# A change to a kernel

A Trainium2 kernel in raw Bass. Each change is traced through the code before it is run; then its result is given, and at the end why.

## The inputs

From the reference program:

~~~python
kernel_name = 'mk_dlrm_tower_d1_rec_r8_c6c21e'
~~~

The reference program's inputs, by name, type and shape:

~~~text
dense_ctx: float32 [2048, 16]
ids: int32 [2048, 39]
tbl_0: float32 [125000, 16]
tbl_1: float32 [1250, 16]
tbl_2: float32 [125000, 16]
tbl_3: float32 [12500, 16]
tbl_4: float32 [12500, 16]
tbl_5: float32 [1000, 16]
tbl_6: float32 [12500, 16]
tbl_7: float32 [12500, 16]
tbl_8: float32 [125000, 16]
tbl_9: float32 [12500, 16]
tbl_10: float32 [125000, 16]
tbl_11: float32 [1000, 16]
tbl_12: float32 [12500, 16]
tbl_13: float32 [1000, 16]
tbl_14: float32 [1250, 16]
tbl_15: float32 [1250, 16]
tbl_16: float32 [1000, 16]
tbl_17: float32 [1250, 16]
tbl_18: float32 [1000, 16]
tbl_19: float32 [1000, 16]
tbl_20: float32 [125000, 16]
tbl_21: float32 [1250, 16]
tbl_22: float32 [12500, 16]
tbl_23: float32 [125000, 16]
tbl_24: float32 [1000, 16]
tbl_25: float32 [12500, 16]
tbl_26: float32 [1000, 16]
tbl_27: float32 [1250, 16]
tbl_28: float32 [1250, 16]
tbl_29: float32 [1000, 16]
tbl_30: float32 [1250, 16]
tbl_31: float32 [1250, 16]
tbl_32: float32 [125000, 16]
tbl_33: float32 [125000, 16]
tbl_34: float32 [1250, 16]
tbl_35: float32 [1250, 16]
tbl_36: float32 [125000, 16]
tbl_37: float32 [12500, 16]
tbl_38: float32 [1250, 16]
W_top1: float32 [272, 512]
b_top1: float32 [512]
W_top2: float32 [512, 256]
b_top2: float32 [256]
W_top3: float32 [256, 1]
L0_rec_W1: float32 [128, 39, 39]
L0_rec_b1: float32 [128]
L0_rec_W2: float32 [128, 128, 39]
L0_rec_b2: float32 [128]
~~~

## The kernel

This version passes the check below.

~~~python
import concourse.bass as bass
from concourse import mybir
from contextlib import ExitStack
BATCH = 2048
FIELDS = 39
DIM = 16
S1 = 128
S2 = 128
DENSE = 16
H1 = 512
H2 = 256
P = 128
TILES = BATCH // P
QUARTERS = 4
QDIMS = DIM // QUARTERS
QCOLS = QDIMS * P
SLABS = QUARTERS * QDIMS
SHIFTS = FIELDS // 2 + 1
PAIRS = SHIFTS * FIELDS
CHUNK_SHIFTS = 3
CHUNKS = -(-SHIFTS // CHUNK_SHIFTS)
CHUNK = CHUNK_SHIFTS * FIELDS
SPREADS = SHIFTS + CHUNK_SHIFTS
XFIELDS = 2 * FIELDS
GROUP = 4
GROUPS = -(-FIELDS // GROUP)
GROUP_OF = [list(range(GROUP * g, min(GROUP * g + GROUP, FIELDS))) for g in range(GROUPS)]
BANKS = 5
A_GROUPS = list(range(0, GROUPS, 2))
D_GROUPS = list(range(1, GROUPS, 2))
NA = len(A_GROUPS)
D_TERMS = sum(len(GROUP_OF[g]) for g in D_GROUPS)
D_UPTO = {g: sum(len(GROUP_OF[x]) for x in D_GROUPS if x <= g) for g in D_GROUPS}
POOL_ADDS = NA - 1
LANES = GROUP + 2
FOLDS = 5
SLOTS = 4
FIELDS_AT = (2, 3)
TURN_AT = (2, 6)
KEEP_AT = (2, 8)
PAIRS_AT = {(1, 7): (2, 0), (2, 1): (2, 1), (2, 5): (2, 2), (2, 9): (2, 3),
            (3, 3): (2, 4), (3, 7): (2, 5), (0, 3): (1, 6)}
USE_AT = {(2, 3): (2, 0), (2, 8): (2, 1), (3, 3): (2, 2), (3, 8): (2, 3),
          (0, 2): (1, 4), (0, 7): (1, 5), (1, 2): (1, 6)}
HEAD_CHUNKS = 4
X1_AT = (1, 4)
SPLIT_AT = (3, 5)
FOLD_AT = {(0, 5): 0, (1, 1): 1, (1, 3): 2, (1, 5): 3, (2, 1): 4}
P1_AT = (2, 7)
P2_AT = (3, 9)
AHEAD = 3
GATHER_SLAB = 6
FIRST_TABLES = 26
LAST_SLAB = 5
LAST_TABLES = FIELDS - FIRST_TABLES
LATE_SLABS = SLABS - GATHER_SLAB
def pair_rows():
    return [(m, (m + k) % FIELDS) for k in range(SHIFTS) for m in range(FIELDS)]
def chunk_shifts(c):
    return range(CHUNK_SHIFTS * c, min(CHUNK_SHIFTS * (c + 1), SHIFTS))
def chunk_size(c):
    return FIELDS * len(chunk_shifts(c))
def dlrm_tower(nc, dense_t, ids, tables, w1_a, w1_b, b1, w2_t, b2, wt1, bt1, wt2, bt2, wt3, out):
    f32 = mybir.dt.float32
    f32r = mybir.dt.float32r
    i32 = mybir.dt.int32
    ALU = mybir.AluOpType
    ACT = mybir.ActivationFunctionType
    AX = mybir.AxisListType
    ctx = ExitStack()
    with ctx:
        def sb(name, shape, dt=f32):
            return ctx.enter_context(nc.sbuf_tensor(name, shape, dt))
        def sem(name):
            return ctx.enter_context(nc.semaphore(name))
        ids_all = sb("ids_all", [P, TILES + 1, FIELDS], i32)
        idx = sb("idx", [P, FIELDS], i32)
        rows = sb("rows", [P, FIELDS, DIM])
        fields = sb("fields", [P, XFIELDS, DIM])
        act_fields = sb("act_fields", [P, NA, GROUP * DIM])
        dve_fields = sb("dve_fields", [P, FIELDS, DIM])
        fields_t = sb("fields_t", [XFIELDS, 2, QCOLS])
        one = sb("one", [P, 2, QCOLS])
        other = sb("other", [P, 2, CHUNKS, QCOLS])
        pairs = sb("pairs", [CHUNK, CHUNKS, QCOLS])
        w1 = sb("w1", [CHUNK, CHUNKS, S1])
        w2_high = sb("w2_high", [P, FIELDS * S2], f32r)
        w2_low = sb("w2_low", [P, FIELDS * S2], f32r)
        x1_full = sb("x1_full", [P, QCOLS])
        x1_high = sb("x1_high", [P, 2, QCOLS], f32r)
        x1_low = sb("x1_low", [P, 2, QCOLS], f32r)
        scaled = sb("scaled", [P, 2, NA, GROUP * S2])
        lanes = sb("lanes", [P, 2, QDIMS, LANES * S2])
        folded = sb("folded", [P, QDIMS, 3 * S2])
        relu_sum = sb("relu_sum", [P, QDIMS, S2])
        p1_part = sb("p1_part", [P, QUARTERS, P])
        p1_t = sb("p1_t", [P, BATCH])
        p2 = sb("p2", [P, TILES, S2])
        dense_sb = sb("dense_sb", [DENSE, BATCH])
        wt1_sb = sb("wt1_sb", [P, 2, H1])
        wt1_dense = sb("wt1_dense", [DENSE, H1])
        wt2_sb = sb("wt2_sb", [P, H1 // P, H2])
        wt3_sb = sb("wt3_sb", [P, H2 // P])
        b1_sb = sb("b1_sb", [P, 1])
        b2_rows = sb("b2_rows", [P, S2])
        bt1_sb = sb("bt1_sb", [P, H1 // P])
        bt2_sb = sb("bt2_sb", [P, H2 // P])
        ident = sb("ident", [P, P])
        w2_raw = other[:].rearrange("p a c n -> p (a c n)")[:, 0:FIELDS * S2]
        h1_sb = other[:].rearrange("p a c n -> p (a c n)")[:, 0:2 * (H1 // P) * QCOLS]
        h1_sb = h1_sb.rearrange("p (a c n) -> p a c n", a=2, n=QCOLS)
        after = scaled[:].rearrange("p a g n -> p (a g n)")
        w1_other = after[0:CHUNK, 0:CHUNKS * S1].rearrange("p (c s) -> p c s", s=S1)
        p2_t = after[:, 0:BATCH]
        h2_sb = after[:, BATCH:BATCH + 2 * (H2 // P) * QCOLS].rearrange("p (a c n) -> p a c n", a=2, n=QCOLS)
        y_row = lanes[:].rearrange("p a d n -> p (a d n)")[0:1, 0:BATCH]
        parts = ctx.enter_context(nc.psum_tensor("parts", [P, BANKS, 512], f32))
        turned = ctx.enter_context(nc.psum_tensor("turned", [P, 2, 512], f32))
        x1_sum = ctx.enter_context(nc.psum_tensor("x1_sum", [P, 512], f32))
        ids_loaded = sem("ids_loaded")
        w1_loaded = sem("w1_loaded")
        w2_loaded = sem("w2_loaded")
        top_loaded = sem("top_loaded")
        ident_cleared = sem("ident_cleared")
        ident_made = sem("ident_made")
        w1_made = sem("w1_made")
        w2_high_made = sem("w2_high_made")
        w2_low_made = sem("w2_low_made")
        idx_copied = sem("idx_copied")
        gathered = sem("gathered")
        fields_copied = sem("fields_copied")
        act_fields_copied = sem("act_fields_copied")
        dve_fields_copied = sem("dve_fields_copied")
        fields_turned = sem("fields_turned")
        fields_t_kept = sem("fields_t_kept")
        spread = [sem(f"spread_{p}") for p in range(2)]
        pairs_made = sem("pairs_made")
        pairs_used = sem("pairs_used")
        x1_full_kept = sem("x1_full_kept")
        x1_high_kept = sem("x1_high_kept")
        x1_low_kept = sem("x1_low_kept")
        p1_part_made = sem("p1_part_made")
        p1_made = sem("p1_made")
        parts_made = sem("parts_made")
        parts_scaled = sem("parts_scaled")
        terms_added = sem("terms_added")
        pool_added = sem("pool_added")
        fold_step = sem("fold_step")
        p2_made = sem("p2_made")
        p2_turned = sem("p2_turned")
        p2_kept = sem("p2_kept")
        h1_made = sem("h1_made")
        h1_kept = sem("h1_kept")
        h2_made = sem("h2_made")
        h2_kept = sem("h2_kept")
        y_made = sem("y_made")
        y_kept = sem("y_kept")
        stored = sem("stored")
        TOP_LOADS = 9
        C1, C2 = H1 // P, H2 // P
        BLOCKS = BATCH // QCOLS
        block = ctx.enter_context(nc.Block())
        @block.sync
        def _(sp):
            sp.dma_start(ids_all[:, 0:1, :], ids[0:P, :].rearrange("(t p) f -> p t f", p=P)).then_inc(ids_loaded, 16)
            sp.dma_start(ids_all[:, 1:TILES, :],
                         ids[P:BATCH, :].rearrange("(t p) f -> p t f", p=P)).then_inc(ids_loaded, 16)
            sp.dma_start(ids_all[:, TILES:TILES + 1, :],
                         ids[0:P, :].rearrange("(t p) f -> p t f", p=P)).then_inc(ids_loaded, 16)
            sp.dma_start(w2_raw, w2_t).then_inc(w2_loaded, 16)
            sp.dma_start(b2_rows[:], bass.AP(tensor=b2.tensor, offset=b2.offset,
                                             ap=[[0, P], [1, S2]])).then_inc(top_loaded, 16)
            sp.dma_start(w1[:], w1_a).then_inc(w1_loaded, 16)
            sp.dma_start(w1_other, w1_b).then_inc(w1_loaded, 16)
            sp.dma_start(b1_sb[:], b1).then_inc(top_loaded, 16)
            sp.dma_start(wt1_sb[:], wt1[0:2 * P, :].rearrange("(c p) n -> p c n", p=P)).then_inc(top_loaded, 16)
            sp.dma_start(wt1_dense[:], wt1[2 * P:2 * P + DENSE, :]).then_inc(top_loaded, 16)
            sp.dma_start(wt2_sb[:], wt2.rearrange("(c p) n -> p c n", p=P)).then_inc(top_loaded, 16)
            sp.dma_start(wt3_sb[:], wt3).then_inc(top_loaded, 16)
            sp.dma_start(bt1_sb[:], bt1).then_inc(top_loaded, 16)
            sp.dma_start(bt2_sb[:], bt2).then_inc(top_loaded, 16)
            sp.dma_start(dense_sb[:], dense_t).then_inc(top_loaded, 16)
            def spread_fields(t, q, head=False):
                sp.wait_ge(fields_t_kept, t * QUARTERS + (q + 1))
                if head:
                    sp.wait_ge(w2_low_made, 1)
                p = q % 2
                for i in range(CHUNK_SHIFTS):
                    sp.dma_start(one[FIELDS * i:FIELDS * (i + 1), p, :], fields_t[0:FIELDS, p, :]).then_inc(spread[p], 16)
                for c in range(CHUNKS):
                    for i, k in enumerate(chunk_shifts(c)):
                        sp.dma_start(other[FIELDS * i:FIELDS * (i + 1), p, c, :],
                                     fields_t[k:k + FIELDS, p, :]).then_inc(spread[p], 16)
            for quarter in range(AHEAD):
                spread_fields(0, quarter, head=quarter == 0)
            def tile(t, last=False):
                for q in range(QUARTERS):
                    if not (last and q + AHEAD >= QUARTERS):
                        spread_fields(t + (q + AHEAD) // QUARTERS, (q + AHEAD) % QUARTERS)
            with sp.Fori(0, TILES - 1) as t:
                tile(t)
            tile(TILES - 1, last=True)
            sp.wait_ge(y_kept, BLOCKS)
            sp.dma_start(out, y_row).then_inc(stored, 16)
            sp.wait_ge(stored, 16)
        @block.gpsimd
        def _(pool):
            def gather(f, rows_of):
                nc.gpsimd.indirect_dma_start(
                    out=rows[:, f, :], out_offset=None, in_=tables[f],
                    in_offset=bass.IndirectOffsetOnAxis(ap=rows_of[:, f:f + 1], axis=0),
                ).then_inc(gathered, 16)
            pool.wait_ge(ids_loaded, 3 * 16)
            nc.gpsimd.tensor_copy(idx[:], ids_all[:, 0, :]).then_inc(idx_copied, 1)
            pool.wait_ge(idx_copied, 1)
            for f in range(FIELDS):
                gather(f, idx)
            nc.gpsimd.memset(ident[:], 0.0).then_inc(ident_cleared, 1)
            pool.wait_ge(ident_cleared, 1)
            nc.gpsimd.affine_select(out=ident[:], in_=ident[:], compare_op=ALU.not_equal, fill=1.0, base=0,
                                    pattern=[[-1, P]], channel_multiplier=1).then_inc(ident_made, 1)
            pool.wait_ge(gathered, 16 * FIELDS)
            nc.gpsimd.tensor_copy(idx[:], ids_all[:, 1, :]).then_inc(idx_copied, 1)
            pool.wait_ge(idx_copied, 2)
            pool.wait_ge(fields_copied, 2)
            for f in range(FIRST_TABLES):
                gather(f, idx)
            def tile(t, first=False, last=False):
                for q in range(QUARTERS):
                    for d in range(QDIMS):
                        i = QDIMS * q + d
                        n = t * SLABS + i
                        into = lanes[:, q % 2, d, 0:GROUP * S2]
                        if i == GATHER_SLAB and not last:
                            pool.wait_ge(gathered, (t + 2) * (16 * FIELDS))
                            nc.gpsimd.tensor_copy(idx[:].unsqueeze(1), ids_all[:, bass.ds(t + 2, 1), :]).then_inc(idx_copied, 1)
                            pool.wait_ge(idx_copied, t + 3)
                            pool.wait_ge(fields_copied, (t + 2) * 2)
                        if not (first and q < 2):
                            pool.wait_ge(fold_step, t * (FOLDS * QUARTERS) + (FOLDS * (q - 2) + 2))
                        for a in range(1, NA):
                            pool.wait_ge(parts_scaled, n * NA + (a + 1))
                            if a > 1:
                                pool.wait_ge(pool_added, n * POOL_ADDS + (a - 1))
                            nc.gpsimd.tensor_tensor(
                                out=into, in0=scaled[:, d % 2, 0, :] if a == 1 else into,
                                in1=scaled[:, d % 2, a, :], op=ALU.add).then_inc(pool_added, 1)
                        if i < LAST_SLAB and not last:
                            for f in range(FIRST_TABLES + LAST_TABLES * i // LAST_SLAB,
                                           FIRST_TABLES + LAST_TABLES * (i + 1) // LAST_SLAB):
                                gather(f, idx)
                        if i >= GATHER_SLAB and not last:
                            j = i - GATHER_SLAB
                            for f in range(FIRST_TABLES * j // LATE_SLABS, FIRST_TABLES * (j + 1) // LATE_SLABS):
                                gather(f, idx)
            tile(0, first=True)
            with pool.Fori(1, TILES - 1) as t:
                tile(t)
            tile(TILES - 1, last=True)
            pool.wait_ge(gathered, TILES * 16 * FIELDS + 16 * FIRST_TABLES)
        @block.scalar
        def _(act):
            def keep_fields_t(t, q, nth=None):
                act.wait_ge(fields_turned, t * QUARTERS + (q + 1))
                if nth not in (0, 1):
                    act.wait_ge(spread[q % 2], t * (16 * SPREADS * QUARTERS // 2) + 16 * SPREADS * (q // 2))
                    act.wait_ge(pairs_made, t * (QUARTERS * CHUNKS) + CHUNKS * (q - 1))
                nc.scalar.activation(fields_t[:, q % 2, :], turned[0:XFIELDS, q % 2, :],
                                     ACT.Copy).then_inc(fields_t_kept, 1)
            def keep_x1(quarter, parity, nth=None):
                act.wait_ge(pairs_used, quarter * CHUNKS + CHUNKS)
                if nth != 0:
                    act.wait_ge(x1_low_kept, quarter)
                    act.wait_ge(p1_part_made, quarter)
                nc.scalar.activation(x1_full[:], x1_sum[:], ACT.Relu, bias=b1_sb[:, 0:1]).then_inc(x1_full_kept, 1)
                if nth not in (0, 1):
                    act.wait_ge(parts_made, quarter * (GROUPS * QDIMS) - GROUPS * QDIMS)
                nc.scalar.activation(x1_high[:, parity, :], x1_sum[:], ACT.Relu,
                                     bias=b1_sb[:, 0:1]).then_inc(x1_high_kept, 1)
            act.wait_ge(top_loaded, 16 * TOP_LOADS)
            for quarter in range(AHEAD):
                keep_fields_t(0, quarter, nth=quarter)
            keep_x1(0, 0, nth=0)
            def tile(t, first=False, last=False):
                act.wait_ge(fields_copied, t * 2 + 2)
                if not first:
                    act.wait_ge(parts_scaled, t * (NA * SLABS))
                nc.scalar.activation(act_fields[:],
                                     fields[:, 0:2 * GROUP * NA, :].rearrange("p (g w) d -> p g (w d)", g=NA)
                                     [:, :, 0:GROUP * DIM], ACT.Copy).then_inc(act_fields_copied, 1)
                act.wait_ge(act_fields_copied, t + 1)
                for q in range(QUARTERS):
                    more = not (last and q == QUARTERS - 1)
                    for d in range(QDIMS):
                        i = QDIMS * q + d
                        n = t * SLABS + i
                        if not (first and i < 2):
                            act.wait_ge(pool_added, n * POOL_ADDS - POOL_ADDS)
                        for a, g in enumerate(A_GROUPS):
                            act.wait_ge(parts_made, n * GROUPS + (g + 1))
                            for j in range(GROUP):
                                at = DIM * j + i
                                last_one = nc.scalar.activation(
                                    scaled[:, d % 2, a, S2 * j:S2 * (j + 1)],
                                    parts[:, g % BANKS, S2 * j:S2 * (j + 1)], ACT.Copy,
                                    scale=act_fields[:, a, at:at + 1])
                            last_one.then_inc(parts_scaled, 1)
                            if (d, g) == X1_AT and more:
                                keep_x1(t * QUARTERS + (q + 1), (q + 1) % 2, nth=1 if first and q == 0 else None)
                            if (d, g) == KEEP_AT and not (last and q + AHEAD >= QUARTERS):
                                keep_fields_t(t + (q + AHEAD) // QUARTERS, (q + AHEAD) % QUARTERS)
            tile(0, first=True)
            with act.Fori(1, TILES - 1) as t:
                tile(t)
            tile(TILES - 1, last=True)
            def keep_p2(b):
                act.wait_ge(p2_turned, b + 1)
                nc.scalar.activation(p2_t[:, QCOLS * b:QCOLS * (b + 1)], turned[:, b % 2, :],
                                     ACT.Copy).then_inc(p2_kept, 1)
            def keep_h1(b):
                if b >= 2:
                    act.wait_ge(h2_made, C2 * (b - 1))
                for c in range(C1):
                    act.wait_ge(h1_made, C1 * b + c + 1)
                    nc.scalar.activation(h1_sb[:, b % 2, c, :], parts[:, c, :], ACT.Relu,
                                         bias=bt1_sb[:, c:c + 1]).then_inc(h1_kept, 1)
            def keep_h2(b):
                if b >= 2:
                    act.wait_ge(y_made, b - 1)
                for c in range(C2):
                    act.wait_ge(h2_made, C2 * b + c + 1)
                    bank = parts[:, 4, :] if c == 0 else x1_sum[:]
                    nc.scalar.activation(h2_sb[:, b % 2, c, :], bank, ACT.Relu,
                                         bias=bt2_sb[:, c:c + 1]).then_inc(h2_kept, 1)
            def keep_y(b):
                act.wait_ge(y_made, b + 1)
                nc.scalar.activation(y_row[:, QCOLS * b:QCOLS * (b + 1)], turned[0:1, b % 2, :],
                                     ACT.Copy).then_inc(y_kept, 1)
            act.wait_ge(pool_added, TILES * SLABS * POOL_ADDS)
            act.wait_ge(p2_made, TILES)
            for b in range(BLOCKS):
                keep_p2(b)
            for step in range(BLOCKS + 2):
                if step < BLOCKS:
                    keep_h1(step)
                if 0 <= step - 1 < BLOCKS:
                    keep_h2(step - 1)
                if 0 <= step - 2 < BLOCKS:
                    keep_y(step - 2)
        @block.vector
        def _(dve):
            def copy_fields(t, first=False):
                dve.wait_ge(gathered, t * (16 * FIELDS) + 16 * FIELDS)
                if not first:
                    dve.wait_ge(fields_turned, t * QUARTERS)
                    dve.wait_ge(act_fields_copied, t)
                    dve.wait_ge(dve_fields_copied, t)
                nc.vector.tensor_copy(fields[:, 0:FIELDS, :], rows[:]).then_inc(fields_copied, 1)
                nc.vector.tensor_copy(fields[:, FIELDS:XFIELDS, :], rows[:, 0:XFIELDS - FIELDS, :]).then_inc(fields_copied, 1)
            def make_pairs(t, q, c, nth=None):
                dve.wait_ge(spread[q % 2], t * (16 * SPREADS * QUARTERS // 2) + 16 * SPREADS * (q // 2 + 1))
                if nth != 0:
                    dve.wait_ge(pairs_used, t * (CHUNKS * QUARTERS) + (CHUNKS * (q - 1) + c + 1))
                k = chunk_size(c)
                nc.vector.tensor_tensor(out=pairs[0:k, c, :], in0=one[0:k, q % 2, :], in1=other[0:k, q % 2, c, :],
                                        op=ALU.mult).then_inc(pairs_made, 1)
            def split_x1(quarter, parity, part, nth=None):
                dve.wait_ge(x1_full_kept, quarter + 1)
                dve.wait_ge(x1_high_kept, quarter + 1)
                if nth not in (0, 1):
                    dve.wait_ge(parts_made, quarter * (GROUPS * QDIMS) - GROUPS * QDIMS)
                nc.vector.tensor_tensor(out=x1_low[:, parity, :], in0=x1_full[:],
                                        in1=x1_high[:, parity, :].bitcast(f32), op=ALU.subtract).then_inc(x1_low_kept, 1)
                nc.vector.tensor_reduce(out=p1_part[:, part, :], in_=x1_full[:].rearrange("p (d b) -> p b d", d=QDIMS),
                                        op=ALU.add, axis=AX.X).then_inc(p1_part_made, 1)
            def fold(step, t, q):
                base = t * (FOLDS * QUARTERS) + FOLDS * q
                if step < 2:
                    d0 = 2 * step
                    dve.wait_ge(pool_added, t * (POOL_ADDS * SLABS) + POOL_ADDS * (QDIMS * q + d0 + 2))
                    dve.wait_ge(terms_added, t * (D_TERMS * SLABS) + D_TERMS * (QDIMS * q + d0 + 2))
                    nc.vector.tensor_tensor(out=folded[:, d0:d0 + 2, :], in0=lanes[:, q % 2, d0:d0 + 2, 0:3 * S2],
                                            in1=lanes[:, q % 2, d0:d0 + 2, 3 * S2:6 * S2],
                                            op=ALU.add).then_inc(fold_step, 1)
                elif step < 4:
                    dve.wait_ge(fold_step, base + step)
                    nc.vector.tensor_tensor(out=folded[:, :, 0:S2], in0=folded[:, :, 0:S2],
                                            in1=folded[:, :, S2 * (step - 1):S2 * step],
                                            op=ALU.add).then_inc(fold_step, 1)
                else:
                    dve.wait_ge(fold_step, base + step)
                    if q == 0:
                        nc.vector.tensor_scalar(out=relu_sum[:], in0=folded[:, :, 0:S2], scalar1=0.0, scalar2=None,
                                                op0=ALU.max).then_inc(fold_step, 1)
                    else:
                        nc.vector.scalar_tensor_tensor(out=relu_sum[:], in0=folded[:, :, 0:S2], scalar=0.0,
                                                       in1=relu_sum[:], op0=ALU.max, op1=ALU.add).then_inc(fold_step, 1)
            def keep_p2(t):
                dve.wait_ge(fold_step, t * (FOLDS * QUARTERS) + FOLDS * QUARTERS)
                nc.vector.tensor_reduce(out=p2[:, bass.ds(t, 1), :].rearrange("p a s -> p (a s)"),
                                        in_=relu_sum[:].rearrange("p d s -> p s d"),
                                        op=ALU.add, axis=AX.X).then_inc(p2_made, 1)
            dve.wait_ge(w2_loaded, 16)
            nc.vector.tensor_copy(w2_high[:], w2_raw).then_inc(w2_high_made, 1)
            dve.wait_ge(w2_high_made, 1)
            nc.vector.tensor_tensor(out=w2_low[:], in0=w2_raw, in1=w2_high[:].bitcast(f32),
                                    op=ALU.subtract).then_inc(w2_low_made, 1)
            dve.wait_ge(w1_loaded, 32)
            nc.vector.tensor_tensor(out=w1[:], in0=w1[:], in1=w1_other, op=ALU.add).then_inc(w1_made, 1)
            copy_fields(0, first=True)
            for c in range(CHUNKS):
                make_pairs(0, 0, c, nth=0)
            for lead, c in sorted(PAIRS_AT.values(), key=lambda x: x[1]):
                if lead == 2:
                    make_pairs(0, 1, c)
            dve.wait_ge(top_loaded, 16 * TOP_LOADS)
            split_x1(0, 0, 0, nth=0)
            def tile(t, first=False, last=False):
                if not first:
                    dve.wait_ge(terms_added, t * (D_TERMS * SLABS))
                nc.vector.tensor_copy(dve_fields[:], fields[:, 0:FIELDS, :]).then_inc(dve_fields_copied, 1)
                dve.wait_ge(dve_fields_copied, t + 1)
                for q in range(QUARTERS):
                    quarter = t * QUARTERS + q
                    for d in range(QDIMS):
                        i = QDIMS * q + d
                        n = t * SLABS + i
                        made = 0
                        for g in D_GROUPS:
                            dve.wait_ge(parts_made, n * GROUPS + (g + 1))
                            for j, m in enumerate(GROUP_OF[g]):
                                into = lanes[:, q % 2, d, S2 * (GROUP + made % 2):S2 * (GROUP + made % 2 + 1)]
                                part = parts[:, g % BANKS, S2 * j:S2 * (j + 1)]
                                scale = dve_fields[:, m, i:i + 1]
                                if made == 1:
                                    nc.vector.tensor_scalar(out=into, in0=part, scalar1=scale, scalar2=None,
                                                            op0=ALU.mult).then_inc(terms_added, 1)
                                else:
                                    if made:
                                        dve.wait_ge(terms_added, n * D_TERMS + (made - 1))
                                    nc.vector.scalar_tensor_tensor(
                                        out=into, in0=part, scalar=scale, in1=into if made else b2_rows[:],
                                        op0=ALU.mult, op1=ALU.add).then_inc(terms_added, 1)
                                made += 1
                            if (d, g) == SPLIT_AT and not (last and q == QUARTERS - 1):
                                split_x1(t * QUARTERS + (q + 1), (q + 1) % 2, (q + 1) % QUARTERS,
                                         nth=1 if first and q == 0 else None)
                            if (d, g) == P1_AT and q == QUARTERS - 1:
                                dve.wait_ge(p1_part_made, t * QUARTERS + QUARTERS)
                                nc.vector.tensor_reduce(out=p1_t[:, bass.ds(t * P, P)],
                                                        in_=p1_part[:].rearrange("p q b -> p b q"),
                                                        op=ALU.add, axis=AX.X).then_inc(p1_made, 1)
                            if (d, g) == FIELDS_AT and q == 1 and not last:
                                copy_fields(t + 1)
                            if (d, g) in PAIRS_AT:
                                lead, c = PAIRS_AT[d, g]
                                if not (last and q + lead >= QUARTERS):
                                    make_pairs(t + (q + lead) // QUARTERS, (q + lead) % QUARTERS, c)
                            if (d, g) in FOLD_AT and not (first and q == 0):
                                before = (t, q - 1) if q else (t - 1, QUARTERS - 1)
                                fold(FOLD_AT[d, g], *before)
                            if (d, g) == P2_AT and q == 0 and not first:
                                keep_p2(t - 1)
            tile(0, first=True)
            with dve.Fori(1, TILES - 1) as t:
                tile(t)
            tile(TILES - 1, last=True)
            for step in range(FOLDS):
                fold(step, TILES - 1, QUARTERS - 1)
            keep_p2(TILES - 1)
        @block.tensor
        def _(pe):
            def turn_fields(t, q, nth=None):
                if nth is None and q == 0:
                    pe.wait_ge(fields_copied, t * 2 + 2)
                if nth not in (0, 1):
                    pe.wait_ge(fields_t_kept, t * QUARTERS + (q - 1))
                for d in range(QDIMS):
                    last_one = nc.tensor.transpose(turned[0:XFIELDS, q % 2, P * d:P * (d + 1)],
                                                   fields[:, :, QDIMS * q + d], ident[:])
                last_one.then_inc(fields_turned, 1)
            def use_pairs(c, quarter, head=False):
                k = chunk_size(c)
                pe.wait_ge(pairs_made, quarter * CHUNKS + (c + 1))
                if c == 0 and not head:
                    pe.wait_ge(x1_high_kept, quarter)
                nc.tensor.matmul(x1_sum[:], w1[0:k, c, :], pairs[0:k, c, :],
                                 start=(c == 0), stop=(c == CHUNKS - 1)).then_inc(pairs_used, 1)
            pe.wait_ge(ident_made, 1)
            pe.wait_ge(w1_made, 1)
            pe.wait_ge(fields_copied, 2)
            for quarter in range(AHEAD):
                turn_fields(0, quarter, nth=quarter)
            for c in range(CHUNKS):
                use_pairs(c, 0, head=True)
            for c in range(HEAD_CHUNKS):
                use_pairs(c, 1)
            pe.wait_ge(w2_low_made, 1)
            def tile(t, first=False, last=False):
                for q in range(QUARTERS):
                    quarter = t * QUARTERS + q
                    pe.wait_ge(x1_high_kept, quarter + 1)
                    pe.wait_ge(x1_low_kept, quarter + 1)
                    for d in range(QDIMS):
                        i = QDIMS * q + d
                        n = t * SLABS + i
                        high = x1_high[:, q % 2, P * d:P * (d + 1)]
                        low = x1_low[:, q % 2, P * d:P * (d + 1)]
                        for g in range(GROUPS):
                            if not (first and i == 0 and g < BANKS):
                                was = g - BANKS if g >= BANKS else g - BANKS + GROUPS
                                slab = n if g >= BANKS else n - 1
                                if was % 2 == 0:
                                    pe.wait_ge(parts_scaled, slab * NA + (was // 2 + 1))
                                else:
                                    pe.wait_ge(terms_added, slab * D_TERMS + D_UPTO[was])
                            m = GROUP_OF[g]
                            w = slice(S2 * m[0], S2 * (m[-1] + 1))
                            into = parts[:, g % BANKS, 0:S2 * len(m)]
                            nc.tensor.matmul(into, high, w2_high[:, w], start=True, stop=False)
                            nc.tensor.matmul(into, high, w2_low[:, w], start=False, stop=False)
                            nc.tensor.matmul(into, low, w2_high[:, w], start=False, stop=True).then_inc(parts_made, 1)
                            if (d, g) in USE_AT:
                                lead, c = USE_AT[d, g]
                                if not (last and q + lead >= QUARTERS):
                                    use_pairs(c, t * QUARTERS + (q + lead))
                            if (d, g) == TURN_AT and not (last and q + AHEAD >= QUARTERS):
                                turn_fields(t + (q + AHEAD) // QUARTERS, (q + AHEAD) % QUARTERS)
            tile(0, first=True)
            with pe.Fori(1, TILES - 1) as t:
                tile(t)
            tile(TILES - 1, last=True)
            pe.wait_ge(top_loaded, 16 * TOP_LOADS)
            pe.wait_ge(p1_made, TILES)
            pe.wait_ge(p2_made, TILES)
            def turn_p2(b):
                if b >= 2:
                    pe.wait_ge(p2_kept, b - 1)
                for j in range(QCOLS // P):
                    last_one = nc.tensor.transpose(turned[:, b % 2, P * j:P * (j + 1)],
                                                   p2[:, QCOLS // P * b + j, :], ident[:])
                last_one.then_inc(p2_turned, 1)
            def make_h1(b):
                cols = slice(QCOLS * b, QCOLS * (b + 1))
                pe.wait_ge(p2_kept, b + 1)
                for c in range(C1):
                    if b:
                        pe.wait_ge(h1_kept, C1 * (b - 1) + c + 1)
                    o = slice(P * c, P * (c + 1))
                    nc.tensor.matmul(parts[:, c, :], wt1_sb[:, 0, o], p1_t[:, cols], start=True, stop=False)
                    nc.tensor.matmul(parts[:, c, :], wt1_sb[:, 1, o], p2_t[:, cols], start=False, stop=False)
                    nc.tensor.matmul(parts[:, c, :], wt1_dense[:, o], dense_sb[:, cols],
                                     start=False, stop=True).then_inc(h1_made, 1)
            def make_h2(b):
                for c in range(C2):
                    if b:
                        pe.wait_ge(h2_kept, C2 * (b - 1) + c + 1)
                    bank = parts[:, 4, :] if c == 0 else x1_sum[:]
                    for k in range(C1):
                        pe.wait_ge(h1_kept, C1 * b + k + 1)
                        last_one = nc.tensor.matmul(bank, wt2_sb[:, k, P * c:P * (c + 1)], h1_sb[:, b % 2, k, :],
                                                    start=(k == 0), stop=(k == C1 - 1))
                    last_one.then_inc(h2_made, 1)
            def make_y(b):
                pe.wait_ge(p2_kept, BLOCKS)
                if b >= 2:
                    pe.wait_ge(y_kept, b - 1)
                for k in range(C2):
                    pe.wait_ge(h2_kept, C2 * b + k + 1)
                    last_one = nc.tensor.matmul(turned[0:1, b % 2, :], wt3_sb[:, k:k + 1], h2_sb[:, b % 2, k, :],
                                                start=(k == 0), stop=(k == C2 - 1))
                last_one.then_inc(y_made, 1)
            for b in range(BLOCKS):
                turn_p2(b)
            for step in range(BLOCKS + 2):
                if step < BLOCKS:
                    make_h1(step)
                if 0 <= step - 1 < BLOCKS:
                    make_h2(step - 1)
                if 0 <= step - 2 < BLOCKS:
                    make_y(step - 2)
def kernel(**inputs):
    import numpy as np
    import concourse.bacc as bacc
    from concourse.bass_utils import run_bass_kernel_spmd
    nc = bacc.Bacc("TRN2", target_bir_lowering=False, num_devices=1)
    arrays = {}
    def given(name, a):
        a = np.ascontiguousarray(a)
        arrays[name] = a
        return nc.dram_tensor(name, a.shape, mybir.dt.from_np(a.dtype), kind="ExternalInput").ap()
    W1 = np.asarray(inputs["L0_rec_W1"])
    firsts, seconds = (list(x) for x in zip(*pair_rows()))
    w1_a = np.zeros((CHUNK * CHUNKS, S1), W1.dtype)
    w1_b = np.zeros((CHUNK * CHUNKS, S1), W1.dtype)
    w1_a[0:PAIRS] = W1[:, firsts, seconds].T
    w1_b[FIELDS:PAIRS] = W1[:, seconds[FIELDS:], firsts[FIELDS:]].T
    def by_chunk(w):
        return w.reshape(CHUNKS, CHUNK, S1).transpose(1, 0, 2)
    W2 = np.asarray(inputs["L0_rec_W2"])
    args = [
        given("dense_t", np.asarray(inputs["dense_ctx"]).T),
        given("ids", np.asarray(inputs["ids"])),
        [given(f"tbl_{f}", np.asarray(inputs[f"tbl_{f}"])) for f in range(FIELDS)],
        given("w1_a", by_chunk(w1_a)),
        given("w1_b", by_chunk(w1_b)),
        given("b1", np.asarray(inputs["L0_rec_b1"]).reshape(S1, 1)),
        given("w2_t", W2.transpose(1, 2, 0).reshape(S1, FIELDS * S2)),
        given("b2", np.asarray(inputs["L0_rec_b2"])),
        given("wt1", np.asarray(inputs["W_top1"])),
        given("bt1", np.asarray(inputs["b_top1"]).reshape(H1 // P, P).T),
        given("wt2", np.asarray(inputs["W_top2"])),
        given("bt2", np.asarray(inputs["b_top2"]).reshape(H2 // P, P).T),
        given("wt3", np.asarray(inputs["W_top3"]).reshape(H2 // P, P).T),
    ]
    out = nc.dram_tensor("y", (1, BATCH), mybir.dt.float32, kind="ExternalOutput").ap()
    dlrm_tower(nc, *args, out)
    r = run_bass_kernel_spmd(nc, [arrays], core_ids=[0])
    return r.results[0]["y"].reshape(BATCH, 1)
~~~

## The check

Each version is built for the chip and then run in the instruction-level simulator with its race detector on. The run must end, and the outputs must be finite and agree with the reference within bounds. A version can fail by a data race, a semaphore race, a deadlock, NaN or inf, wrong values, a read of memory that it has not written, or a refusal by the build. The simulator fills memory that was never written with NaN and refuses most reads of bytes that still belong to an earlier tile.

## Change 1, to the kernel above

~~~diff
--- before.py
+++ after.py
@@ -20,7 +20,6 @@
 CHUNK_SHIFTS = 3
 CHUNKS = -(-SHIFTS // CHUNK_SHIFTS)
 CHUNK = CHUNK_SHIFTS * FIELDS
-SPREADS = SHIFTS + CHUNK_SHIFTS
 XFIELDS = 2 * FIELDS
 GROUP = 4
 GROUPS = -(-FIELDS // GROUP)
@@ -36,13 +35,16 @@
 FOLDS = 5
 SLOTS = 4
 FIELDS_AT = (2, 3)
-TURN_AT = (2, 6)
-KEEP_AT = (2, 8)
+TURN_AT = (2, 9)
+KEEP_AT = (3, 0)
 PAIRS_AT = {(1, 7): (2, 0), (2, 1): (2, 1), (2, 5): (2, 2), (2, 9): (2, 3),
             (3, 3): (2, 4), (3, 7): (2, 5), (0, 3): (1, 6)}
 USE_AT = {(2, 3): (2, 0), (2, 8): (2, 1), (3, 3): (2, 2), (3, 8): (2, 3),
           (0, 2): (1, 4), (0, 7): (1, 5), (1, 2): (1, 6)}
-HEAD_CHUNKS = 4
+FIRST_PAIRS_AT = {(0, 1): (1, 0), (0, 3): (1, 1), (0, 5): (1, 2), (0, 7): (1, 3),
+                  (0, 9): (1, 4), (1, 1): (1, 5), (1, 3): (1, 6)}
+FIRST_USE_AT = {(0, 3): (1, 0), (0, 5): (1, 1), (0, 7): (1, 2), (0, 9): (1, 3),
+                (1, 1): (1, 4), (1, 3): (1, 5), (1, 5): (1, 6)}
 X1_AT = (1, 4)
 SPLIT_AT = (3, 5)
 FOLD_AT = {(0, 5): 0, (1, 1): 1, (1, 3): 2, (1, 5): 3, (2, 1): 4}
@@ -54,6 +56,11 @@
 LAST_SLAB = 5
 LAST_TABLES = FIELDS - FIRST_TABLES
 LATE_SLABS = SLABS - GATHER_SLAB
+def chunk_at(places, first_places, here, first_quarter):
+    if not first_quarter:
+        return places.get(here)
+    two_ahead = {at: what for at, what in places.items() if what[0] == 2}
+    return {**two_ahead, **first_places}.get(here)
 def pair_rows():
     return [(m, (m + k) % FIELDS) for k in range(SHIFTS) for m in range(FIELDS)]
 def chunk_shifts(c):
@@ -111,8 +118,8 @@
         h1_sb = h1_sb.rearrange("p (a c n) -> p a c n", a=2, n=QCOLS)
         after = scaled[:].rearrange("p a g n -> p (a g n)")
         w1_other = after[0:CHUNK, 0:CHUNKS * S1].rearrange("p (c s) -> p c s", s=S1)
-        p2_t = after[:, 0:BATCH]
-        h2_sb = after[:, BATCH:BATCH + 2 * (H2 // P) * QCOLS].rearrange("p (a c n) -> p a c n", a=2, n=QCOLS)
+        p2_t = other[:].rearrange("p a c n -> p (a c n)")[:, 2 * (H1 // P) * QCOLS:2 * (H1 // P) * QCOLS + BATCH]
+        h2_sb = after[:, 0:2 * (H2 // P) * QCOLS].rearrange("p (a c n) -> p a c n", a=2, n=QCOLS)
         y_row = lanes[:].rearrange("p a d n -> p (a d n)")[0:1, 0:BATCH]
         parts = ctx.enter_context(nc.psum_tensor("parts", [P, BANKS, 512], f32))
         turned = ctx.enter_context(nc.psum_tensor("turned", [P, 2, 512], f32))
@@ -133,7 +140,8 @@
         dve_fields_copied = sem("dve_fields_copied")
         fields_turned = sem("fields_turned")
         fields_t_kept = sem("fields_t_kept")
-        spread = [sem(f"spread_{p}") for p in range(2)]
+        one_spread = [sem(f"one_spread_{p}") for p in range(2)]
+        other_spread = [[sem(f"other_spread_{p}_{c}") for c in range(CHUNKS)] for p in range(2)]
         pairs_made = sem("pairs_made")
         pairs_used = sem("pairs_used")
         x1_full_kept = sem("x1_full_kept")
@@ -186,11 +194,11 @@
                     sp.wait_ge(w2_low_made, 1)
                 p = q % 2
                 for i in range(CHUNK_SHIFTS):
-                    sp.dma_start(one[FIELDS * i:FIELDS * (i + 1), p, :], fields_t[0:FIELDS, p, :]).then_inc(spread[p], 16)
+                    sp.dma_start(one[FIELDS * i:FIELDS * (i + 1), p, :], fields_t[0:FIELDS, p, :]).then_inc(one_spread[p], 16)
                 for c in range(CHUNKS):
                     for i, k in enumerate(chunk_shifts(c)):
                         sp.dma_start(other[FIELDS * i:FIELDS * (i + 1), p, c, :],
-                                     fields_t[k:k + FIELDS, p, :]).then_inc(spread[p], 16)
+                                     fields_t[k:k + FIELDS, p, :]).then_inc(other_spread[p][c], 16)
             for quarter in range(AHEAD):
                 spread_fields(0, quarter, head=quarter == 0)
             def tile(t, last=False):
@@ -263,7 +271,6 @@
             def keep_fields_t(t, q, nth=None):
                 act.wait_ge(fields_turned, t * QUARTERS + (q + 1))
                 if nth not in (0, 1):
-                    act.wait_ge(spread[q % 2], t * (16 * SPREADS * QUARTERS // 2) + 16 * SPREADS * (q // 2))
                     act.wait_ge(pairs_made, t * (QUARTERS * CHUNKS) + CHUNKS * (q - 1))
                 nc.scalar.activation(fields_t[:, q % 2, :], turned[0:XFIELDS, q % 2, :],
                                      ACT.Copy).then_inc(fields_t_kept, 1)
@@ -336,15 +343,19 @@
                 act.wait_ge(y_made, b + 1)
                 nc.scalar.activation(y_row[:, QCOLS * b:QCOLS * (b + 1)], turned[0:1, b % 2, :],
                                      ACT.Copy).then_inc(y_kept, 1)
-            act.wait_ge(pool_added, TILES * SLABS * POOL_ADDS)
-            act.wait_ge(p2_made, TILES)
-            for b in range(BLOCKS):
+            act.wait_ge(pairs_made, TILES * QUARTERS * CHUNKS)
+            for b in range(BLOCKS - 1):
                 keep_p2(b)
             for step in range(BLOCKS + 2):
                 if step < BLOCKS:
                     keep_h1(step)
+                if step == 1:
+                    act.wait_ge(pool_added, TILES * SLABS * POOL_ADDS)
                 if 0 <= step - 1 < BLOCKS:
                     keep_h2(step - 1)
+                if step == 1:
+                    keep_p2(BLOCKS - 1)
+                    act.wait_ge(p2_made, TILES)
                 if 0 <= step - 2 < BLOCKS:
                     keep_y(step - 2)
         @block.vector
@@ -358,7 +369,9 @@
                 nc.vector.tensor_copy(fields[:, 0:FIELDS, :], rows[:]).then_inc(fields_copied, 1)
                 nc.vector.tensor_copy(fields[:, FIELDS:XFIELDS, :], rows[:, 0:XFIELDS - FIELDS, :]).then_inc(fields_copied, 1)
             def make_pairs(t, q, c, nth=None):
-                dve.wait_ge(spread[q % 2], t * (16 * SPREADS * QUARTERS // 2) + 16 * SPREADS * (q // 2 + 1))
+                turns = t * (QUARTERS // 2) + (q // 2 + 1)
+                dve.wait_ge(one_spread[q % 2], turns * (16 * CHUNK_SHIFTS))
+                dve.wait_ge(other_spread[q % 2][c], turns * (16 * len(chunk_shifts(c))))
                 if nth != 0:
                     dve.wait_ge(pairs_used, t * (CHUNKS * QUARTERS) + (CHUNKS * (q - 1) + c + 1))
                 k = chunk_size(c)
@@ -410,9 +423,6 @@
             copy_fields(0, first=True)
             for c in range(CHUNKS):
                 make_pairs(0, 0, c, nth=0)
-            for lead, c in sorted(PAIRS_AT.values(), key=lambda x: x[1]):
-                if lead == 2:
-                    make_pairs(0, 1, c)
             dve.wait_ge(top_loaded, 16 * TOP_LOADS)
             split_x1(0, 0, 0, nth=0)
             def tile(t, first=False, last=False):
@@ -452,8 +462,9 @@
                                                         op=ALU.add, axis=AX.X).then_inc(p1_made, 1)
                             if (d, g) == FIELDS_AT and q == 1 and not last:
                                 copy_fields(t + 1)
-                            if (d, g) in PAIRS_AT:
-                                lead, c = PAIRS_AT[d, g]
+                            coming = chunk_at(PAIRS_AT, FIRST_PAIRS_AT, (d, g), first and q == 0)
+                            if coming:
+                                lead, c = coming
                                 if not (last and q + lead >= QUARTERS):
                                     make_pairs(t + (q + lead) // QUARTERS, (q + lead) % QUARTERS, c)
                             if (d, g) in FOLD_AT and not (first and q == 0):
@@ -493,8 +504,6 @@
                 turn_fields(0, quarter, nth=quarter)
             for c in range(CHUNKS):
                 use_pairs(c, 0, head=True)
-            for c in range(HEAD_CHUNKS):
-                use_pairs(c, 1)
             pe.wait_ge(w2_low_made, 1)
             def tile(t, first=False, last=False):
                 for q in range(QUARTERS):
@@ -520,8 +529,9 @@
                             nc.tensor.matmul(into, high, w2_high[:, w], start=True, stop=False)
                             nc.tensor.matmul(into, high, w2_low[:, w], start=False, stop=False)
                             nc.tensor.matmul(into, low, w2_high[:, w], start=False, stop=True).then_inc(parts_made, 1)
-                            if (d, g) in USE_AT:
-                                lead, c = USE_AT[d, g]
+                            coming = chunk_at(USE_AT, FIRST_USE_AT, (d, g), first and q == 0)
+                            if coming:
+                                lead, c = coming
                                 if not (last and q + lead >= QUARTERS):
                                     use_pairs(c, t * QUARTERS + (q + lead))
                             if (d, g) == TURN_AT and not (last and q + AHEAD >= QUARTERS):
@@ -532,8 +542,10 @@
             tile(TILES - 1, last=True)
             pe.wait_ge(top_loaded, 16 * TOP_LOADS)
             pe.wait_ge(p1_made, TILES)
-            pe.wait_ge(p2_made, TILES)
+            pe.wait_ge(terms_added, TILES * SLABS * D_TERMS)
+            pe.wait_ge(parts_scaled, TILES * SLABS * NA)
             def turn_p2(b):
+                pe.wait_ge(p2_made, QCOLS // P * (b + 1))
                 if b >= 2:
                     pe.wait_ge(p2_kept, b - 1)
                 for j in range(QCOLS // P):
@@ -570,13 +582,15 @@
                     last_one = nc.tensor.matmul(turned[0:1, b % 2, :], wt3_sb[:, k:k + 1], h2_sb[:, b % 2, k, :],
                                                 start=(k == 0), stop=(k == C2 - 1))
                 last_one.then_inc(y_made, 1)
-            for b in range(BLOCKS):
+            for b in range(BLOCKS - 1):
                 turn_p2(b)
             for step in range(BLOCKS + 2):
                 if step < BLOCKS:
                     make_h1(step)
                 if 0 <= step - 1 < BLOCKS:
                     make_h2(step - 1)
+                if step == 1:
+                    turn_p2(BLOCKS - 1)
                 if 0 <= step - 2 < BLOCKS:
                     make_y(step - 2)
 def kernel(**inputs):
~~~

### Trace

1. Hunks in order.
 - Constants: `SPREADS` and `HEAD_CHUNKS` go; `TURN_AT` becomes (2, 9), `KEEP_AT` (3, 0); `FIRST_PAIRS_AT` and `FIRST_USE_AT` are new.
 - `chunk_at` picks the chunk for a (d, g) place, with a special map for the first quarter.
 - `p2_t` moves from `scaled` to `other`; `h2_sb` moves to the start of `scaled`.
 - Two `spread` semaphores become two `one_spread` and fourteen `other_spread`; the SP increments follow.
 - `keep_fields_t` loses its spread wait.
 - The ACT tail waits on `pairs_made` first, then on `pool_added` and `p2_made` inside step 1; `keep_p2(3)` moves into step 1.
 - `make_pairs` has two waits, `one_spread` and its chunk's `other_spread`.
 - The DVE and PE heads lose their quarter 1 chunks; the tile loops use `chunk_at`.
 - The PE tail waits on `terms_added` and `parts_scaled` in full, on `p2_made` per block, and turns block 3 in step 1.

2. Names and places. The only users of `SPREADS`, `spread` and `HEAD_CHUNKS` are the removed lines. `GROUPS` is 10. `KEEP_AT` g=0 is in `A_GROUPS`; the g of every `FIRST_PAIRS_AT` key is odd, so DVE visits each; PE visits all g. No place is silently skipped.

3. Spread counts. Each turn of a parity issues 3 DMAs into `one` (48) and 3 per chunk into `other` (48), or 2 for chunk 6 (32), since 20 shifts are 6·3+2. `turns = t * (QUARTERS // 2) + (q // 2 + 1)`: quarter 0 gives 1, quarter 2 gives 2, tile 7 quarter 3 gives 16, tile 15 quarter 3 gives 32. Each wait asks the full sum of everything issued for that semaphore so far.
 The Trainium skill's DMA page warns that DMAs of different turns sharing a semaphore can fill each other's counts. Can turn 2 of parity 0 start before DVE met turn 1? SP for quarter 2 waits `fields_t_kept` 3, and ACT's third keep waits `pairs_made` 7, which follows all seven chunk waits of quarter 0. In general keep Q waits 7·(Q−1), meaning quarters up to Q−2 are finished. Thus no foreign increment reaches a pending wait.

4. The wait removed from `keep_fields_t`. It guarded DMA reads of `fields_t[:, p, :]`. Does anything still guard them? Every `make_pairs` waits the complete `one_spread` and its own `other_spread`; the seven chunks together cover all 23 DMAs. ACT's `act.wait_ge(pairs_made, t * (QUARTERS * CHUNKS) + CHUNKS * (q - 1))` therefore implies them. For quarter 3 it asks 14, for quarter 4 (t=1, q=0) 21, for quarter 63 434. The same chain protects `one` and `other` from the next spread. Closed.

5. First quarter order on DVE. The head makes quarter 0 (`pairs_made` 7). With q=0 of tile 0, `FIRST_PAIRS_AT` makes (1,0) to (1,6) at (0,1) through (1,3), giving 14; the lead 2 entries then make quarter 2 chunks 0 to 5 from (1,7) to (3,7), giving 20; q=1 at (0,3) makes chunk 6, giving 21. The keys of the two maps do not collide: the lead 2 keys start at (1,7).
 On PE, quarter 1 is used at (0,3) through (1,5), quarter 2 chunks 0 to 3 at (2,3) through (3,8), then chunks 4 to 6 in q=1. `start` and `stop` on `x1_sum` stay in chunk order, with no two groups open at once. Use (1,0) waits `x1_high_kept` 1, so the read of quarter 0 is over before `start`.
 `pairs[:, c]` reuse: quarter 1 chunk c waits `pairs_used` c+1, met by the head; quarter 2 chunk 0 at (1,7) waits 8, met by PE at (0,3).

6. Can these block? PE at (0,3) needs `pairs_made` 8, from DVE at (0,1), which needs only `parts_made` 2, already issued. Each PE use sits at least one D group after the matching DVE place, so DVE never needs a later matmul. DVE also needs spread 1: SP needs `fields_t_kept` 2, given in ACT's head.
 ACT at (1,4) calls `keep_x1(1)`, waiting `pairs_used` 14, whose last use is on PE at (1,5), one group later. PE group 5 of slab 1 needs group 0 of slab 1 scaled, and ACT did that before (1,4). DVE's chunk 6 at (1,3) does not wait for ACT's (1,4). The wait is met.

7. Later turn and keep. PE turns quarter q+3 at (2,9), before group 0 of slab 3. ACT's keep at (3,0) first waits that group's `parts_made`, so the turn has been issued. For quarter 4 PE waits `fields_copied` 4; DVE copies at q=1 (2,3), needing `fields_turned` 4, given at q=0 (2,9), and the next tile's gathers, not dependent on q=1 (2,9). The keep's 21 is reached at q=1 (0,3). The pairs of quarter q+3 are first needed at (1,7) of the next quarter, after this keep. No cycle. Transposes write bank Q%2 only after `fields_t_kept` Q−1, which includes quarter Q−2's read of that bank.

8. New homes in the tail. `other` has 2·7·512 = 7168 columns; `h1_sb` holds 0 to 4095 and `p2_t` 4096 to 6143. They are disjoint and inside. ACT's `act.wait_ge(pairs_made, TILES * QUARTERS * CHUNKS)` asks 448, the total of 64·7, so every spread and every DVE read of `other` is finished. The last chunk comes at tile 15, q=2 (0,3), lead 1: it is issued because 2+1 is below 4.
 `h2_sb` takes columns 0 to 2047 of the 5120 in `scaled`. Its first write, `keep_h2(0)`, follows `pool_added` in full, so Pool's reads are over. The `keep_h1` and `keep_p2` calls that come before it do not touch `scaled`.
 `y_row` lies in `lanes`; `keep_y(0)` runs in step 2, after both `pool_added` and `p2_made` 16, the latter after the last fold. Closed.

9. PSUM in the tail. Formerly `p2_made` 16 before all turns implied that every read of `parts` was over. Now `terms_added` 256·19 and `parts_scaled` 256·5 say so directly; D groups hold 4·4+3 = 19 terms. `x1_sum` was last read by `keep_x1(63)`, already awaited through `x1_high_kept` 64. For `turned`, keep of quarter 63 feeds spread, pairs and x1, hence that same `x1_high_kept` wait. No bank has an unfinished reader.

10. Tail by blocks. `turn_p2(b)` waits `p2_made` 4, 8, 12, then 16, matching the tiles read; while DVE finishes tile 15, PE reads tiles 0 to 11 only. `turn_p2(2)` waits `p2_kept` 1. In step 1 PE does `make_h1(1)`, `make_h2(0)`, `turn_p2(3)`; ACT does `keep_h1(1)`, `keep_h2(0)`, `keep_p2(3)`: same order, no cycle. `turn_p2(3)` waits `p2_kept` 2, so bank 1 is read. `make_y(0)` waits `p2_kept` 4, so block 2 has left bank 0 and block 3 has left bank 1. `make_h1(3)` asks 4 in step 3, after `turn_p2(3)`.
 `keep_h1(2)` waits `h2_made` 2, issued in step 1. The `h2_sb` halves keep their `y_made` guards.

11. Forecast. No fault was found in counts, ordering, bounds or cycles. The riskiest new access is ACT's write of `p2_t` into `other` while DVE and Pool still finish the last tile; the wait for `pairs_made` 448 closes it. The next riskiest is the overwrite of `fields_t` without its own spread wait, closed by the per-chunk waits behind `pairs_made`. The version should pass.

Verdict before the run: it passes the check (chance of passing: 93 in 100).

### Result

The version passed the check.

## Why change 1 passed

A near version failed with a data race:

~~~text
PsumBankConflict: PSUM bank conflict (core 0): PE WRITE(parts) and the earlier DVE READ(parts) both use PSUM bank 0, partitions 0-31, and nothing orders them: the earlier instruction is DVE instruction #5830 and engine PE is only synchronized with DVE instructions through #5826.
[cut]
~~~

From that version to this one:

~~~diff
--- before.py
+++ after.py
@@ -36,6 +36,6 @@
 SLOTS = 4
 FIELDS_AT = (2, 3)
-TURN_AT = (2, 6)
-KEEP_AT = (2, 8)
+TURN_AT = (2, 9)
+KEEP_AT = (3, 0)
 PAIRS_AT = {(1, 7): (2, 0), (2, 1): (2, 1), (2, 5): (2, 2), (2, 9): (2, 3),
             (3, 3): (2, 4), (3, 7): (2, 5), (0, 3): (1, 6)}
@@ -543,4 +543,6 @@
             pe.wait_ge(top_loaded, 16 * TOP_LOADS)
             pe.wait_ge(p1_made, TILES)
+            pe.wait_ge(terms_added, TILES * SLABS * D_TERMS)
+            pe.wait_ge(parts_scaled, TILES * SLABS * NA)
             def turn_p2(b):
                 pe.wait_ge(p2_made, QCOLS // P * (b + 1))
~~~

The easiest place to break was PE's first matmul of `make_h1(0)`, which writes `parts[:, 0, :]`. The change lets PE get there after `turn_p2(2)`, which asks `p2_made` 12, while DVE may still be working on tile 15. In the old tail, `p2_made` 16 came before every turn. It implied that all reads of `parts` had finished, because `keep_p2` follows the folds and these wait for `terms_added` and `pool_added`.

The in-loop waits do not cover this. In the last slab PE waits only for groups 0 to 4; for DVE the furthest is group 8's wait for `D_UPTO[3]`, 8 of 19 terms. Group 5 also uses bank 0 (5 % 5), and nothing awaits its four DVE terms.

The near version lacks `pe.wait_ge(terms_added, TILES * SLABS * D_TERMS)` and the `parts_scaled` wait. Its message reports a PE write and a DVE read of bank 0, with PE synchronized through #5826 and the read at #5830. That read is likely group 5's last term. The passing version asks 256·19 = 4864 terms and 256·5 = 1280 scalings.

The rule is in the message and the Trainium skill's PSUM page: different engines using one bank and quadrant must be ordered. The near version's `TURN_AT` and `KEEP_AT` also differ, but they do not order the tail.

On a chip. No chip run of this version is shown, and a pass in the simulator leaves that open.

The trace in hindsight. The forecast was right. Step 9 decided it: it saw that the old `p2_made` 16 had covered the reads of `parts`, and that `terms_added` and `parts_scaled` now do so directly, with the recounted totals 256·19 and 256·5. The near version's message confirms the DVE half of this; the ACT half (`parts_scaled` removed alone) is not run. Step 11 ranked the `p2_t` move as riskiest, while the near run broke at `parts`, a risk that step 9 had closed. The pass agrees with the trace on the split spread counts, the first-quarter chunk order and the moved turn and keep.

To carry over. When a tail wait is weakened from all tiles to the tiles of one block, list every buffer and PSUM bank the old wait covered by implication, and check that each reader of the last tile is still awaited before that bank is reused.
